# A change to a kernel

A Trainium2 kernel in raw Bass for eight cores. Each change is traced through the code before it is run; then its result is given, and at the end why.

## The inputs

From the reference program:

~~~python
kernel_name = 'mk_seq_postln_d1_jaxref_1024_094fe8'
~~~

The reference program's inputs, by name, type and shape, before any split over the cores:

~~~text
L0_attn_x: float32 [16, 2048, 1024]
L0_attn_in_proj_w: float32 [1024, 4096]
L0_attn_conv_w: float32 [2048, 1, 4]
L0_attn_conv_b: float32 [2048]
L0_attn_x_proj_w: float32 [2048, 96]
L0_attn_dt_proj_w: float32 [64, 2048]
L0_attn_dt_proj_b: float32 [2048]
L0_attn_A_log: float32 [2048, 16]
L0_attn_D: float32 [2048]
L0_attn_out_proj_w: float32 [2048, 1024]
L0_attn_fg_w: float32 [1024, 1024]
L0_attn_fg_b: float32 [1024]
L0_ffn_Wg: float32 [1024, 8]
L0_ffn_bg: float32 [8]
L0_ffn_We: float32 [1024, 1024]
L0_ffn_be: float32 [1024]
~~~

## The kernel

This version passes the check below. Parts that the changes do not touch are left out, as marked.

~~~python
import numpy as np
from contextlib import ExitStack
import concourse.bass as bass
import concourse.mybir as mybir
from concourse.ap import AP as RawAP
from concourse.bass_utils import run_bass_kernel_spmd
F32 = mybir.dt.float32
BF16 = mybir.dt.bfloat16
AF = mybir.ActivationFunctionType
ALU = mybir.AluOpType
D = 1024
DI = 2048
S = 2048
N = 16
DTR = 64
BLOC = 2
CS = 512
SH = 1024
NCORE = 8
NDC = DI // 128
NMC = D // 128
EPS = 1e-5
NIT = BLOC * (S // CS)
NG = 4
GN = N // NG
SEG = SH + 1
NSEG = BLOC * (S // SH)
NU = NSEG * NDC
def bcast(src_ap, parts, n):
    return RawAP(src_ap.tensor, src_ap.offset, [[0, parts], [1, n]])
def ap3(t, offset, dims):
    base = t[:, :]
    return RawAP(base.tensor, base.offset + offset, dims)
def wait(eng, sem, value):
    if value > 0:
        eng.wait_ge(sem, value)
class Chain:
    def __init__(self, eng, sem):
        self.eng, self.sem, self.n = eng, sem, 0
    def mark(self, ins):
        ins.then_inc(self.sem, 1)
        self.n += 1
    def settle(self):
        self.eng.wait_ge(self.sem, self.n)
def stage_c_order(k):
# ... lines 46 to 48 left out
    last = ["s0", "s1", "s2", "out"] if 2 <= k else []
# ... lines 50 to 57 left out
def build_nc():
    nc = bass.Bass("TRN2", target_bir_lowering=False)
    x_fm = nc.dram_tensor("x_fm", [BLOC, D, S], F32, kind="ExternalInput").ap()
    w_in = nc.dram_tensor("w_in", [D, 2 * DI], F32, kind="ExternalInput").ap()
    w_xp = nc.dram_tensor("w_xp", [DI, 96], F32, kind="ExternalInput").ap()
    w_dt = nc.dram_tensor("w_dt", [DTR, DI], F32, kind="ExternalInput").ap()
    w_out = nc.dram_tensor("w_out", [DI, D], F32, kind="ExternalInput").ap()
    w_fg = nc.dram_tensor("w_fg", [D, D], F32, kind="ExternalInput").ap()
    w_wg = nc.dram_tensor("w_wg", [D, 8], F32, kind="ExternalInput").ap()
    w_we = nc.dram_tensor("w_we", [D, D], F32, kind="ExternalInput").ap()
    conv_w = nc.dram_tensor("conv_w", [DI, 4], F32, kind="ExternalInput").ap()
    conv_b = nc.dram_tensor("conv_b", [DI], F32, kind="ExternalInput").ap()
    dt_b = nc.dram_tensor("dt_b", [DI], F32, kind="ExternalInput").ap()
    a_log = nc.dram_tensor("a_log", [DI, N], F32, kind="ExternalInput").ap()
    d_vec = nc.dram_tensor("d_vec", [DI], F32, kind="ExternalInput").ap()
    fg_b = nc.dram_tensor("fg_b", [D], F32, kind="ExternalInput").ap()
    bg = nc.dram_tensor("bg", [8], F32, kind="ExternalInput").ap()
    be = nc.dram_tensor("be", [D], F32, kind="ExternalInput").ap()
    out_fm = nc.dram_tensor("out_fm", [BLOC, D, S], F32,
                            kind="ExternalOutput").ap()
    u_hbm = nc.dram_tensor("u_hbm", [BLOC, NDC, 128, S], BF16, kind="Internal").ap()
    z_hbm = nc.dram_tensor("z_hbm", [BLOC, NDC, 128, S], BF16, kind="Internal").ap()
    y_hbm = nc.dram_tensor("y_hbm", [BLOC, NDC, 128, S], BF16, kind="Internal").ap()
    xdblb_hbm = nc.dram_tensor("xdblb_hbm", [32, BLOC * S], BF16, kind="Internal").ap()
    ident_hbm = nc.dram_tensor("ident_hbm", [128, 128], BF16, kind="Internal").ap()
    with ExitStack() as top:
        block = top.enter_context(nc.Block())
        def sem(name):
            return top.enter_context(nc.semaphore(name))
        def sb(name, shape, dt=F32, stack=top):
            return stack.enter_context(nc.sbuf_tensor(name, shape, dt))
        def ps(name, shape, stack=top):
            return stack.enter_context(nc.psum_tensor(name, shape, F32))
        warena = sb("warena", [128, 32832], BF16)
# ... lines 92 to 95 left out
        ident = sb("ident", [128, 128], BF16)
        ab = ExitStack()
        wxp = sb("wxp", [128, NDC * 96], BF16, ab)
        wdt = sb("wdt", [64, DI], BF16, ab)
        xdbl_b = sb("xdbl_b", [96, BLOC * S], BF16, ab)
        acol = sb("acol", [128, NDC * N], F32, ab)
        cw = sb("cw", [128, NDC * 4], F32, ab)
        cb = sb("cb", [128, NDC], F32, ab)
        dtbc = sb("dtbc", [128, NDC], F32, ab)
        dcol = sb("dcol", [128, NDC], F32, ab)
        hstate = sb("hstate", [128, NDC * N], F32, ab)
        def w_in_ap(kc, mc):
            return warena[:, kc * 4096 + mc * 128:kc * 4096 + (mc + 1) * 128]
        def w_out_ap(dc, mc):
            return warena[:, dc * 1024 + mc * 128:dc * 1024 + (mc + 1) * 128]
        def w_fg_ap(kc, mc):
            return warena[:, 16384 + kc * 1024 + mc * 128:
                          16384 + kc * 1024 + (mc + 1) * 128]
        def w_we_ap(kc, mc):
            return warena[:, 24576 + kc * 1024 + mc * 128:
                          24576 + kc * 1024 + (mc + 1) * 128]
        def w_wg_ap(kc):
            return warena[:, 32768 + kc * 8:32768 + (kc + 1) * 8]
        sa = ExitStack()
        wstage = sb("wstage", [128, 4096], F32, sa)
# ... lines 121 to 123 left out
        xs = [sb(f"xs{i}", [128, 8 * CS], F32, sa) for i in range(2)]
        xbb = [sb(f"xb{i}", [128, 8 * CS], BF16, sa) for i in range(2)]
# ... lines 126 to 130 left out
        xdbl = sb("xdbl", [96, BLOC * S], F32, sa)
        psA = [ps(f"psA{i}", [128, CS], sa) for i in range(4)]
        psX = ps("psX", [96, CS], sa)
        sa.close()
        st = ExitStack()
        dabg = [sb(f"dabg{i}", [128, GN * SEG], F32, st) for i in range(2)]
        dubg = sb("dubg", [128, GN * SEG], BF16, st)
        hbg = [sb(f"hbg{i}", [128, GN * SEG], BF16, st) for i in range(2)]
        prodg = [sb(f"prodg{i}", [128, GN * SH], BF16, st) for i in range(2)]
        dt32 = [sb(f"dt32{i}", [128, SH], F32, st) for i in range(2)]
        rawb = sb("rawb", [128, SH], F32, st)
        tmpb = sb("tmpb", [128, SH], F32, st)
        dub16 = [sb(f"dub16{i}", [128, SH], BF16, st) for i in range(2)]
        u_sb = [sb(f"usb{i}", [128, SH], BF16, st) for i in range(2)]
        z_sb = [sb(f"zsb{i}", [128, SH], BF16, st) for i in range(2)]
        y32 = sb("y32", [128, SH], F32, st)
        ybf = [sb(f"ybf{i}", [128, SH], BF16, st) for i in range(2)]
        psD = ps("psD", [128, SH], st)
        psY = ps("psY", [128, SH], st)
        st.close()
# ... lines 151 to 185 left out
        s_idld = sem("s_idld")
# ... lines 187 to 189 left out
        s_wdt = sem("s_wdt")
        s_vec = sem("s_vec")
# ... lines 192 to 203 left out
        s_xdbl = sem("s_xdbl")
        s_xdb = sem("s_xdb")
        s_bcst = sem("s_bcst")
        s_bc = sem("s_bc")
        s_uz = [sem("s_uz0"), sem("s_uz1")]
        s_dtmm = sem("s_dtmm")
        s_raw = sem("s_raw")
        s_min = sem("s_min")
        s_sp = sem("s_sp")
        s_dt = sem("s_dt")
        s_da = sem("s_da")
        s_scan = sem("s_scan")
        s_prod = sem("s_prod")
        s_ymm = sem("s_ymm")
        s_yd = sem("s_yd")
        s_y = sem("s_y")
        s_yst = [sem("s_yst0"), sem("s_yst1")]
        s_zero = sem("s_zero")
# ... lines 222 to 251 left out
        NST = 2 * NIT
        def sp_program(e):
# ... lines 254 to 257 left out
            e.dma_start(out=diag, in_=onebf[:, :],
                        allow_slow_non_contiguous=True).then_inc(s_iddg, 16)
            e.wait_ge(s_iddg, 16)
            e.dma_start(out=ident[:, :], in_=ident_hbm).then_inc(s_idld, 16)
            for kc in range(8):
                wait(e, s_wcast, kc)
# ... lines 264 to 268 left out
            e.wait_ge(s_wcast, 8)
            e.dma_start(out=wstage[0:64, 0:DI], in_=w_dt).then_inc(s_wdt, 16)
            for dc in range(NDC):
                d0, d1 = dc * 128, (dc + 1) * 128
                e.dma_start(out=alst[:, dc * 16:(dc + 1) * 16],
                            in_=a_log[d0:d1, :]).then_inc(s_vec, 16)
                e.dma_start(out=cw[:, dc * 4:(dc + 1) * 4],
                            in_=conv_w[d0:d1, :]).then_inc(s_vec, 16)
                e.dma_start(out=cb[:, dc:dc + 1],
                            in_=conv_b[d0:d1].unsqueeze(1)).then_inc(s_vec, 16)
                e.dma_start(out=dtbc[:, dc:dc + 1],
                            in_=dt_b[d0:d1].unsqueeze(1)).then_inc(s_vec, 16)
                e.dma_start(out=dcol[:, dc:dc + 1],
                            in_=d_vec[d0:d1].unsqueeze(1)).then_inc(s_vec, 16)
            for mc in range(NMC):
                m0, m1 = mc * 128, (mc + 1) * 128
                e.dma_start(out=fgbc[:, mc:mc + 1],
                            in_=fg_b[m0:m1].unsqueeze(1)).then_inc(s_vec2, 16)
                e.dma_start(out=bec[:, mc:mc + 1],
                            in_=be[m0:m1].unsqueeze(1)).then_inc(s_vec2, 16)
            e.dma_start(out=bgrep[:, :],
                        in_=bcast(bg.unsqueeze(0), 128, 8)).then_inc(s_vec2, 16)
            def load_x(it):
                b, sc = divmod(it, S // CS)
                par = it % 2
                xsb = xs[par][:, :]
                xfb = x_fm[b, :, sc * CS:sc * CS + CS]
                wait(e, s_xb, it - 1)
                e.dma_start(
                    out=RawAP(xsb.tensor, xsb.offset,
                              [[8 * CS, 128], [CS, 8], [1, CS]]),
                    in_=RawAP(xfb.tensor, xfb.offset,
                              [[S, 128], [128 * S, 8], [1, CS]])
                ).then_inc(s_x[par], 16)
# ... lines 303 to 328 left out
            e.wait_ge(s_xdb, 1)
            e.dma_start(out=xdblb_hbm[:, :], in_=xdbl_b[64:96, :]).then_inc(s_bcst, 16)
            e.wait_ge(s_bcst, 16)
            e.wait_ge(s_ust, 64 * NIT)
            e.wait_ge(s_zst, 64 * NIT)
            wab = warena[:, :]
            for seg in range(NSEG):
                b, sh = divmod(seg, S // SH)
                h0 = sh * SH
                col0 = b * S + h0
                e.wait_ge(s_in, 32 * NIT)
                wait(e, s_prod, NG * NDC * seg)
                for grp in range(4):
                    r0 = grp * 8
                    xh = xdblb_hbm[r0, col0:col0 + SH]
                    e.dma_start(
                        out=RawAP(wab.tensor, wab.offset + r0 * SH,
# ... lines 346 to 348 left out
                    ).then_inc(s_bc, 16)
                def load_uz(g):
                    dc, p = g % NDC, g % 2
                    wait(e, s_y, g - 1)
                    e.dma_start(out=u_sb[p][:, :],
                                in_=u_hbm[b, dc, :, h0:h0 + SH]).then_inc(s_uz[p], 16)
                    e.dma_start(out=z_sb[p][:, :],
                                in_=z_hbm[b, dc, :, h0:h0 + SH]).then_inc(s_uz[p], 16)
                load_uz(seg * NDC)
                for dc in range(NDC):
# ... lines 359 to 361 left out
                    e.wait_ge(s_y, g + 1)
                    e.dma_start(out=y_hbm[b, dc, :, h0:h0 + SH],
                                in_=ybf[g % 2][:, :]).then_inc(s_yst[g % 2], 16)
            for p in range(2):
                e.wait_ge(s_yst[p], 16 * (NU // 2))
            n = 0
            for dc in range(NDC):
# ... lines 369 to 418 left out
        def pe_program(e):
            for it in range(NIT):
# ... lines 421 to 423 left out
                for mc in range(32):
# ... lines 425 to 427 left out
                    if mc < 4 or mc >= 20:
                        wait(e, s_z, 16 * it + (mc - 19 if mc >= 20 else 0))
                    for kc in range(8):
                        mm = e.matmul(psA[mc % 4][:, :], w_in_ap(kc, mc),
                                      xbb[par][:, kc * CS:(kc + 1) * CS],
                                      start=(kc == 0), stop=(kc == 7))
                    mm.then_inc(s_in, 1)
                e.wait_ge(s_u, 16 * (it + 1))
                e.wait_ge(s_dvew, 1)
                wait(e, s_xdbl, it)
                for dc in range(NDC):
                    mm = e.matmul(psX[:, :], wxp[:, dc * 96:(dc + 1) * 96],
                                  ub[:, dc * CS:(dc + 1) * CS],
                                  start=(dc == 0), stop=(dc == NDC - 1))
                mm.then_inc(s_xp, 1)
            e.wait_ge(s_xdb, 1)
            e.wait_ge(s_z, 16 * NIT)
            e.wait_ge(s_idld, 16)
            def glue(g):
                seg, dc = divmod(g, NDC)
                col0 = seg * SH
                wait(e, s_raw, g)
                for hh in (0, 512):
                    mm = e.matmul(psD[:, hh:hh + 512],
                                  wdt[:, dc * 128:(dc + 1) * 128],
                                  xdbl_b[0:64, col0 + hh:col0 + hh + 512],
                                  start=True, stop=True)
                mm.then_inc(s_dtmm, 1)
            for seg in range(NSEG):
                glue(seg * NDC)
                for dc in range(NDC):
                    g = seg * NDC + dc
                    if dc + 1 < NDC:
                        glue(g + 1)
                    wait(e, s_yd, g)
                    for q in range(NG):
                        e.wait_ge(s_prod, g * NG + q + 1)
                        for j in range(GN):
                            for hh in (0, 512):
                                mm = e.matmul(psY[:, hh:hh + 512], ident[:, :],
                                              prodg[q % 2][:, j * SH + hh:
                                                           j * SH + hh + 512],
                                              start=(q == 0 and j == 0),
                                              stop=(q == NG - 1 and j == GN - 1))
                        mm.then_inc(s_ymm, 1)
            e.wait_ge(s_y, NU)
            e.wait_ge(s_k, 3)
            e.wait_ge(s_wc, NDC + 2 * NMC)
            pb = 0
            nstat = 0
            for k in range(NIT + 2):
                for kind, it, what in stage_c_order(k):
# ... lines 480 to 502 left out
                    elif what == "s0":
                        L = ln1[par]
# ... lines 505 to 558 left out
                    elif kind == "A" and what[0] == "e":
                        for mc in (what[1], what[1] + 1):
# ... lines 561 to 567 left out
                            for kc in range(NMC):
                                mm = e.matmul(psN[pp][:, :], w_we_ap(kc, mc),
                                              xlnb[:, kc * CS:(kc + 1) * CS],
                                              start=(kc == 0), stop=(kc == NMC - 1))
                            mm.then_inc(s_mme, 1)
        def act_program(e):
            own = Chain(e, s_act)
            e.wait_ge(s_vec, 16 * 5 * NDC)
            e.activation(out=acol[:, :], in_=alst[:, :],
                         func=AF.Exp).then_inc(s_aexp, 1)
            for it in range(NIT):
                for mc in range(32):
                    e.wait_ge(s_in, it * 32 + mc + 1)
                    if mc < 16:
                        xp = mc % 2
                        wait(e, s_conv, it * 16 + mc - 1)
                        e.activation(out=xi_pad[xp][:, 3:3 + CS], in_=psA[mc % 4][:, :],
                                     func=AF.Copy).then_inc(s_xi, 1)
                        for dc in ([mc - 1] if mc >= 1 else []) + ([15] if mc == 15 else []):
                            e.wait_ge(s_conv, it * 16 + dc + 1)
# ... lines 588 to 590 left out
                            e.activation(out=ub[:, dc * CS:(dc + 1) * CS],
                                         in_=cacc[dc % 2][:, :], func=AF.Silu,
                                         bias=cb[:, dc:dc + 1]).then_inc(s_u, 1)
                    else:
                        zc = mc - 16
                        if zc == 0:
                            wait(e, s_zst, 64 * it)
                        e.activation(out=z_all[:, zc * CS:(zc + 1) * CS],
                                     in_=psA[mc % 4][:, :],
                                     func=AF.Silu).then_inc(s_z, 1)
            e.wait_ge(s_xdb, 1)
            e.wait_ge(s_ust, 64 * NIT)
            e.wait_ge(s_zst, 64 * NIT)
            e.wait_ge(s_bcst, 16)
            e.wait_ge(s_zero, 2)
            def glue(g):
                dc = g % NDC
                e.wait_ge(s_dtmm, g + 1)
                wait(e, s_dt, g)
                e.activation(out=rawb[:, :], in_=psD[:, :], func=AF.Identity,
                             bias=dtbc[:, dc:dc + 1]).then_inc(s_raw, 1)
                e.wait_ge(s_min, g + 1)
                own.mark(e.activation(out=tmpb[:, :], in_=tmpb[:, :], func=AF.Exp))
                own.settle()
                e.activation(out=tmpb[:, :], in_=tmpb[:, :], func=AF.Ln,
                             bias=1.0).then_inc(s_sp, 1)
            def decays(g):
                dc, p = g % NDC, g % 2
                e.wait_ge(s_dt, g + 1)
                for q in range(NG):
                    wait(e, s_scan, g * NG + q - 1)
                    for j in range(GN):
                        n = q * GN + j
                        a = e.activation(
                            out=dabg[q % 2][:, j * SEG + 1:j * SEG + 1 + SH],
                            in_=dt32[p][:, :], func=AF.Exp,
                            scale=acol[:, dc * 16 + n:dc * 16 + n + 1])
                    a.then_inc(s_da, 1)
            for seg in range(NSEG):
                glue(seg * NDC)
                for dc in range(NDC):
                    g = seg * NDC + dc
                    if dc + 1 < NDC:
                        glue(g + 1)
                    decays(g)
            e.wait_ge(s_y, NU)
            e.wait_ge(s_vec2, 16 * (2 * NMC + 1))
            nstat = 0
            for k in range(NIT + 2):
                for kind, it, what in stage_c_order(k):
                    par = it % 2
                    if kind == "F" and what != "load":
# ... lines 643 to 646 left out
                        e.activation(out=fgb2[:, mh * CS:(mh + 1) * CS],
                                     in_=psF[pp][:, :], func=AF.Sigmoid,
                                     bias=fgbc[:, mc:mc + 1]).then_inc(s_fgm, 1)
                        e.activation(out=nfb[:, mh * CS:(mh + 1) * CS],
                                     in_=psN[pp][:, :],
# ... lines 652 to 665 left out
                    elif what == "sm1":
                        e.wait_ge(s_lg, it + 1)
                        e.activation(out=lgt[:, :], in_=lgt[:, :],
                                     func=AF.Exp).then_inc(s_ex, 1)
        def dve_program(e):
            own = Chain(e, s_dve)
            e.memset(ones32[:, :], 1.0).then_inc(s_const, 1)
            e.memset(ident[:, :], 0.0).then_inc(s_const, 1)
            e.memset(onebf[:, :], 1.0).then_inc(s_const, 1)
            for kc in range(8):
                e.wait_ge(s_win, 16 * (kc + 1))
                e.tensor_copy(warena[:, kc * 4096:(kc + 1) * 4096],
                              wstage[:, :]).then_inc(s_wcast, 1)
            e.wait_ge(s_wxp, 16 * NDC)
            e.tensor_copy(wxp[:, :], vstage[:, :]).then_inc(s_dvew, 1)
            e.wait_ge(s_wdt, 16)
            own.mark(e.tensor_copy(wdt[:, :], wstage[0:64, 0:DI]))
# ... lines 683 to 685 left out
            e.wait_ge(s_vec, 16 * 5 * NDC)
            for it in range(NIT):
# ... lines 688 to 694 left out
                e.tensor_copy(xbb[par][:, :], xs[par][:, :]).then_inc(s_xb, 1)
# ... lines 696 to 717 left out
                e.tensor_copy(xdbl[:, it * CS:(it + 1) * CS],
                              psX[:, :]).then_inc(s_xdbl, 1)
            e.wait_ge(s_xdbl, NIT)
            e.tensor_copy(xdbl_b[:, :], xdbl[:, :]).then_inc(s_xdb, 1)
            e.wait_ge(s_bcst, 16)
            e.wait_ge(s_ust, 64 * NIT)
            e.wait_ge(s_zst, 64 * NIT)
            e.memset(dabg[0][:, :], 0.0).then_inc(s_zero, 1)
            e.memset(dabg[1][:, :], 0.0).then_inc(s_zero, 1)
            def glue(g):
                p = g % 2
                e.wait_ge(s_raw, g + 1)
                e.tensor_scalar(tmpb[:, :], rawb[:, :], 30.0, None,
                                ALU.min).then_inc(s_min, 1)
                e.wait_ge(s_sp, g + 1)
                e.tensor_max(dt32[p][:, :], tmpb[:, :], rawb[:, :]).then_inc(s_dt, 1)
                e.wait_ge(s_uz[p], 32 * (g // 2 + 1))
                e.wait_ge(s_dt, g + 1)
                own.mark(e.tensor_tensor(dub16[p][:, :], dt32[p][:, :], u_sb[p][:, :],
                                         ALU.mult))
            def group(g, q):
                seg, dc = divmod(g, NDC)
                sh = seg % (S // SH)
                i, n0, gp, p = g * NG + q, q * GN, q % 2, g % 2
                icols = ap3(dubg, 0, [[GN * SEG, 128], [SEG, GN], [1, 1]])
                hcols = hstate[:, dc * 16 + n0:dc * 16 + n0 + GN]
                if sh == 0:
                    own.mark(e.memset(icols, 0.0))
                else:
                    own.mark(e.tensor_copy(icols, hcols))
                own.settle()
                own.mark(e.tensor_tensor(
                    ap3(dubg, 1, [[GN * SEG, 128], [SEG, GN], [1, SH]]),
                    ap3(dub16[p], 0, [[SH, 128], [0, GN], [1, SH]]),
                    ap3(warena, n0 * SH, [[32832, 128], [SH, GN], [1, SH]]),
                    ALU.mult))
                own.settle()
                e.wait_ge(s_da, i + 1)
                e.tensor_tensor_scan(hbg[gp][:, :], dabg[gp][:, :], dubg[:, :], 0.0,
                                     ALU.mult, ALU.add).then_inc(s_scan, 1)
                e.wait_ge(s_scan, i + 1)
                if sh == 0:
                    own.mark(e.tensor_copy(
                        hcols, ap3(hbg[gp], SH, [[GN * SEG, 128], [SEG, GN], [1, 1]])))
                    own.settle()
                wait(e, s_ymm, i - 1)
                e.tensor_tensor(
                    ap3(prodg[gp], 0, [[GN * SH, 128], [SH, GN], [1, SH]]),
                    ap3(hbg[gp], 1, [[GN * SEG, 128], [SEG, GN], [1, SH]]),
                    ap3(warena, 16384 + n0 * SH, [[32832, 128], [SH, GN], [1, SH]]),
                    ALU.mult).then_inc(s_prod, 1)
            for seg in range(NSEG):
                e.wait_ge(s_bc, 64 * (seg + 1))
                glue(seg * NDC)
                for dc in range(NDC):
                    g = seg * NDC + dc
                    p = g % 2
                    if dc + 1 < NDC:
                        glue(g + 1)
                    own.settle()
                    for q in range(NG):
                        group(g, q)
                    e.wait_ge(s_ymm, NG * (g + 1))
                    e.scalar_tensor_tensor(y32[:, :], u_sb[p][:, :],
                                           dcol[:, dc:dc + 1], psY[:, :],
                                           ALU.mult, ALU.add).then_inc(s_yd, 1)
                    e.wait_ge(s_yd, g + 1)
                    wait(e, s_yst[p], 16 * (g // 2))
                    e.tensor_tensor(ybf[p][:, :], y32[:, :], z_sb[p][:, :],
                                    ALU.mult).then_inc(s_y, 1)
            for p in range(2):
                e.wait_ge(s_yst[p], 16 * (NU // 2))
            e.wait_ge(s_ymm, NG * NU)
            e.wait_ge(s_da, NG * NU)
# ... lines 792 to 812 left out
            for k in range(NIT + 2):
                for kind, it, what in stage_c_order(k):
                    par = it % 2
                    L = ln1[par]
# ... lines 817 to 921 left out
_NC_CACHE = []
# ... lines 923 to 941 left out
        dt_b=np.ascontiguousarray(L0_attn_dt_proj_b, dtype=np.float32),
# ... lines 943 to 959 left out
~~~

## The check

Each version is built for the chip and then run in the instruction-level simulator with its race detector on. The run must end, and the outputs must be finite and agree with the reference within bounds. A version can fail by a data race, a semaphore race, a deadlock, NaN or inf, wrong values, a read of memory that it has not written, or a refusal by the build. The simulator fills memory that was never written with NaN and refuses most reads of bytes that still belong to an earlier tile.

## Change 1, to the kernel above

~~~diff
--- before.py
+++ after.py
@@ -23,9 +23,13 @@
 NIT = BLOC * (S // CS)
 NG = 4
 GN = N // NG
-SEG = SH + 1
+NTB = SH // 128
 NSEG = BLOC * (S // SH)
 NU = NSEG * NDC
+PPU = 4
+BTD = 1
+LAG = 6
+FIN = 8
 def bcast(src_ap, parts, n):
     return RawAP(src_ap.tensor, src_ap.offset, [[0, parts], [1, n]])
 def ap3(t, offset, dims):
@@ -96,12 +100,13 @@
         ident = sb("ident", [128, 128], BF16)
         ab = ExitStack()
         wxp = sb("wxp", [128, NDC * 96], BF16, ab)
-        wdt = sb("wdt", [64, DI], BF16, ab)
+        wdt = sb("wdt", [DTR + 2, DI], BF16, ab)
+        dtx = sb("dtx", [DTR + 2, BLOC * S], BF16, ab)
         xdbl_b = sb("xdbl_b", [96, BLOC * S], BF16, ab)
+        diagd = sb("diagd", [128, NDC * 256], BF16, ab)
         acol = sb("acol", [128, NDC * N], F32, ab)
         cw = sb("cw", [128, NDC * 4], F32, ab)
         cb = sb("cb", [128, NDC], F32, ab)
-        dtbc = sb("dtbc", [128, NDC], F32, ab)
         dcol = sb("dcol", [128, NDC], F32, ab)
         hstate = sb("hstate", [128, NDC * N], F32, ab)
         def w_in_ap(kc, mc):
@@ -121,6 +126,9 @@
         vstage = sb("vstage", [128, NDC * 96], F32, sa)
         alst = sb("alst", [128, NDC * N], F32, sa)
         onebf = sb("onebf", [128, 1], BF16, sa)
+        dtlo = sb("dtlo", [65, DI], BF16, sa)
+        dhi = sb("dhi", [128, NDC], BF16, sa)
+        dlo = sb("dlo", [128, NDC], BF16, sa)
         xs = [sb(f"xs{i}", [128, 8 * CS], F32, sa) for i in range(2)]
         xbb = [sb(f"xb{i}", [128, 8 * CS], BF16, sa) for i in range(2)]
         ub = sb("ub0", [128, NDC * CS], BF16, sa)
@@ -128,25 +136,24 @@
         xi_pad = [sb(f"xi_pad{i}", [128, CS + 3], BF16, sa) for i in range(2)]
         cacc = [sb(f"cacc{i}", [128, CS], BF16, sa) for i in range(2)]
         tailsb = sb("tailsb", [128, NDC * 3], BF16, sa)
-        xdbl = sb("xdbl", [96, BLOC * S], F32, sa)
         psA = [ps(f"psA{i}", [128, CS], sa) for i in range(4)]
         psX = ps("psX", [96, CS], sa)
         sa.close()
         st = ExitStack()
-        dabg = [sb(f"dabg{i}", [128, GN * SEG], F32, st) for i in range(2)]
-        dubg = sb("dubg", [128, GN * SEG], BF16, st)
-        hbg = [sb(f"hbg{i}", [128, GN * SEG], BF16, st) for i in range(2)]
-        prodg = [sb(f"prodg{i}", [128, GN * SH], BF16, st) for i in range(2)]
+        da = [sb(f"da{i}", [128, SH], F32, st) for i in range(3)]
+        bt = sb("bt", [128, NTB * N], BF16, st)
+        hb = [sb(f"hb{i}", [128, GN * SH], BF16, st) for i in range(2)]
+        prod = [sb(f"prod{i}", [128, GN * SH], BF16, st) for i in range(2)]
         dt32 = [sb(f"dt32{i}", [128, SH], F32, st) for i in range(2)]
-        rawb = sb("rawb", [128, SH], F32, st)
-        tmpb = sb("tmpb", [128, SH], F32, st)
-        dub16 = [sb(f"dub16{i}", [128, SH], BF16, st) for i in range(2)]
+        spx = sb("spx", [128, SH], F32, st)
+        du = sb("du", [128, SH], BF16, st)
+        dut = [sb(f"dut{i}", [128, NTB * 128], BF16, st) for i in range(2)]
         u_sb = [sb(f"usb{i}", [128, SH], BF16, st) for i in range(2)]
         z_sb = [sb(f"zsb{i}", [128, SH], BF16, st) for i in range(2)]
-        y32 = sb("y32", [128, SH], F32, st)
         ybf = [sb(f"ybf{i}", [128, SH], BF16, st) for i in range(2)]
         psD = ps("psD", [128, SH], st)
         psY = ps("psY", [128, SH], st)
+        psb = [ps(f"psb{i}", [128, SH], st) for i in range(2)]
         st.close()
         ab.close()
         sc_ = ExitStack()
@@ -202,23 +209,28 @@
         s_zst = sem("s_zst")
         s_xp = sem("s_xp")
         s_xdbl = sem("s_xdbl")
-        s_xdb = sem("s_xdb")
         s_bcst = sem("s_bcst")
-        s_bc = sem("s_bc")
+        s_dtlo = sem("s_dtlo")
+        s_lo = sem("s_lo")
+        s_diagd = sem("s_diagd")
+        s_bt = sem("s_bt")
+        s_crep = sem("s_crep")
+        s_diag = sem("s_diag")
         s_uz = [sem("s_uz0"), sem("s_uz1")]
         s_dtmm = sem("s_dtmm")
-        s_raw = sem("s_raw")
-        s_min = sem("s_min")
         s_sp = sem("s_sp")
         s_dt = sem("s_dt")
+        s_du = sem("s_du")
+        s_dut = [sem("s_dut0"), sem("s_dut1")]
+        s_bmm = sem("s_bmm")
         s_da = sem("s_da")
         s_scan = sem("s_scan")
+        s_hst = sem("s_hst")
         s_prod = sem("s_prod")
         s_ymm = sem("s_ymm")
-        s_yd = sem("s_yd")
+        s_ygrp = sem("s_ygrp")
         s_y = sem("s_y")
         s_yst = [sem("s_yst0"), sem("s_yst1")]
-        s_zero = sem("s_zero")
         s_wl = sem("s_wl")
         s_wc = sem("s_wc")
         s_k = sem("s_k")
@@ -268,6 +280,9 @@
                             in_=w_xp[dc * 128:(dc + 1) * 128, :]).then_inc(s_wxp, 16)
             e.wait_ge(s_wcast, 8)
             e.dma_start(out=wstage[0:64, 0:DI], in_=w_dt).then_inc(s_wdt, 16)
+            e.dma_start(out=wstage[64:65, 0:DI], in_=dt_b.unsqueeze(0)).then_inc(s_wdt, 16)
+            e.wait_ge(s_dtlo, 1)
+            e.dma_start(out=wdt[65:66, :], in_=dtlo[64:65, :]).then_inc(s_lo, 16)
             for dc in range(NDC):
                 d0, d1 = dc * 128, (dc + 1) * 128
                 e.dma_start(out=alst[:, dc * 16:(dc + 1) * 16],
@@ -276,8 +291,6 @@
                             in_=conv_w[d0:d1, :]).then_inc(s_vec, 16)
                 e.dma_start(out=cb[:, dc:dc + 1],
                             in_=conv_b[d0:d1].unsqueeze(1)).then_inc(s_vec, 16)
-                e.dma_start(out=dtbc[:, dc:dc + 1],
-                            in_=dt_b[d0:d1].unsqueeze(1)).then_inc(s_vec, 16)
                 e.dma_start(out=dcol[:, dc:dc + 1],
                             in_=d_vec[d0:d1].unsqueeze(1)).then_inc(s_vec, 16)
             for mc in range(NMC):
@@ -326,7 +339,7 @@
                         in_=RawAP(zab.tensor, zab.offset + d0 * CS,
                                   [[NDC * CS, 128], [CS, 4], [1, CS]])
                     ).then_inc(s_zst, 16)
-            e.wait_ge(s_xdb, 1)
+            e.wait_ge(s_xdbl, NIT)
             e.dma_start(out=xdblb_hbm[:, :], in_=xdbl_b[64:96, :]).then_inc(s_bcst, 16)
             e.wait_ge(s_bcst, 16)
             e.wait_ge(s_ust, 64 * NIT)
@@ -337,16 +350,19 @@
                 h0 = sh * SH
                 col0 = b * S + h0
                 e.wait_ge(s_in, 32 * NIT)
-                wait(e, s_prod, NG * NDC * seg)
-                for grp in range(4):
-                    r0 = grp * 8
-                    xh = xdblb_hbm[r0, col0:col0 + SH]
+                wait(e, s_diag, 4 * seg)
+                e.dma_start_transpose(
+                    out=ap3(bt, 0, [[NTB * N, 128], [N, NTB], [1, N]]),
+                    in_=xdblb_hbm[0:N, col0:col0 + SH]).then_inc(s_bt, 16)
+                wait(e, s_prod, PPU * NDC * seg)
+                for grp in range(2):
+                    xh = xdblb_hbm[N + 8 * grp, col0:col0 + SH]
                     e.dma_start(
-                        out=RawAP(wab.tensor, wab.offset + r0 * SH,
+                        out=RawAP(wab.tensor, wab.offset + 16384 + grp * 8 * SH,
                                   [[32832, 128], [SH, 8], [1, SH]]),
                         in_=RawAP(xh.tensor, xh.offset,
                                   [[0, 128], [BLOC * S, 8], [1, SH]])
-                    ).then_inc(s_bc, 16)
+                    ).then_inc(s_crep, 16)
                 def load_uz(g):
                     dc, p = g % NDC, g % 2
                     wait(e, s_y, g - 1)
@@ -354,14 +370,25 @@
                                 in_=u_hbm[b, dc, :, h0:h0 + SH]).then_inc(s_uz[p], 16)
                     e.dma_start(out=z_sb[p][:, :],
                                 in_=z_hbm[b, dc, :, h0:h0 + SH]).then_inc(s_uz[p], 16)
+                def store_y(g):
+                    e.wait_ge(s_y, g + 1)
+                    e.dma_start(out=y_hbm[b, g % NDC, :, h0:h0 + SH],
+                                in_=ybf[g % 2][:, :]).then_inc(s_yst[g % 2], 16)
+                def turn_du(g):
+                    p = g % 2
+                    e.wait_ge(s_du, g + 1)
+                    wait(e, s_bmm, N * (g - 1))
+                    e.dma_start_transpose(
+                        out=ap3(dut[p], 0, [[NTB * 128, 128], [128, NTB], [1, 128]]),
+                        in_=du[:, :]).then_inc(s_dut[p], 16)
                 load_uz(seg * NDC)
+                turn_du(seg * NDC)
                 for dc in range(NDC):
                     g = seg * NDC + dc
                     if dc + 1 < NDC:
                         load_uz(g + 1)
-                    e.wait_ge(s_y, g + 1)
-                    e.dma_start(out=y_hbm[b, dc, :, h0:h0 + SH],
-                                in_=ybf[g % 2][:, :]).then_inc(s_yst[g % 2], 16)
+                        turn_du(g + 1)
+                    store_y(g)
             for p in range(2):
                 e.wait_ge(s_yst[p], 16 * (NU // 2))
             n = 0
@@ -440,36 +467,68 @@
                                   ub[:, dc * CS:(dc + 1) * CS],
                                   start=(dc == 0), stop=(dc == NDC - 1))
                 mm.then_inc(s_xp, 1)
-            e.wait_ge(s_xdb, 1)
+            e.wait_ge(s_xdbl, NIT)
             e.wait_ge(s_z, 16 * NIT)
             e.wait_ge(s_idld, 16)
+            e.wait_ge(s_lo, 16)
+            e.wait_ge(s_diagd, 2)
             def glue(g):
                 seg, dc = divmod(g, NDC)
                 col0 = seg * SH
-                wait(e, s_raw, g)
+                wait(e, s_dt, g)
                 for hh in (0, 512):
                     mm = e.matmul(psD[:, hh:hh + 512],
                                   wdt[:, dc * 128:(dc + 1) * 128],
-                                  xdbl_b[0:64, col0 + hh:col0 + hh + 512],
+                                  dtx[:, col0 + hh:col0 + hh + 512],
                                   start=True, stop=True)
                 mm.then_inc(s_dtmm, 1)
+            def drive(i):
+                g, n = divmod(i, N)
+                seg = g // NDC
+                if n == 0:
+                    e.wait_ge(s_dut[g % 2], 16 * (g // 2 + 1))
+                if n % 4 == 0 and g % NDC == 0:
+                    e.wait_ge(s_diag, 4 * seg + n // 4 + 1)
+                wait(e, s_scan, i - 1)
+                for tb in range(NTB):
+                    mm = e.matmul(psb[i % 2][:, tb * 128:(tb + 1) * 128],
+                                  dut[g % 2][:, tb * 128:(tb + 1) * 128],
+                                  warena[:, (n * NTB + tb) * 128:(n * NTB + tb + 1) * 128],
+                                  start=True, stop=True)
+                mm.then_inc(s_bmm, 1)
+            def gather(i):
+                g, n = divmod(i, N)
+                if n == 0:
+                    wait(e, s_y, g)
+                if n % GN == 0:
+                    e.wait_ge(s_prod, i // GN + 1)
+                for hh in (0, 512):
+                    mm = e.matmul(psY[:, hh:hh + 512], ident[:, :],
+                                  prod[(i // GN) % 2][:, (n % GN) * SH + hh:
+                                                      (n % GN) * SH + hh + 512],
+                                  start=(n == 0), stop=False)
+                mm.then_inc(s_ymm, 1)
+                if n == N - 1:
+                    dc = g % NDC
+                    for part in range(2):
+                        for hh in (0, 512):
+                            mm = e.matmul(psY[:, hh:hh + 512],
+                                          diagd[:, dc * 256 + part * 128:
+                                                dc * 256 + part * 128 + 128],
+                                          u_sb[g % 2][:, hh:hh + 512],
+                                          start=False, stop=(part == 1),
+                                          skip_group_check=True)
+                    mm.then_inc(s_ygrp, 1)
             for seg in range(NSEG):
+                first, last = seg * NDC * N, (seg + 1) * NDC * N
                 glue(seg * NDC)
-                for dc in range(NDC):
-                    g = seg * NDC + dc
-                    if dc + 1 < NDC:
-                        glue(g + 1)
-                    wait(e, s_yd, g)
-                    for q in range(NG):
-                        e.wait_ge(s_prod, g * NG + q + 1)
-                        for j in range(GN):
-                            for hh in (0, 512):
-                                mm = e.matmul(psY[:, hh:hh + 512], ident[:, :],
-                                              prodg[q % 2][:, j * SH + hh:
-                                                           j * SH + hh + 512],
-                                              start=(q == 0 and j == 0),
-                                              stop=(q == NG - 1 and j == GN - 1))
-                        mm.then_inc(s_ymm, 1)
+                for i in range(first, last + LAG):
+                    if i < last:
+                        if i % N == 8 and i // N + 1 < (seg + 1) * NDC:
+                            glue(i // N + 1)
+                        drive(i)
+                    if i - LAG >= first:
+                        gather(i - LAG)
             e.wait_ge(s_y, NU)
             e.wait_ge(s_k, 3)
             e.wait_ge(s_wc, NDC + 2 * NMC)
@@ -572,7 +631,7 @@
                             mm.then_inc(s_mme, 1)
         def act_program(e):
             own = Chain(e, s_act)
-            e.wait_ge(s_vec, 16 * 5 * NDC)
+            e.wait_ge(s_vec, 16 * 4 * NDC)
             e.activation(out=acol[:, :], in_=alst[:, :],
                          func=AF.Exp).then_inc(s_aexp, 1)
             for it in range(NIT):
@@ -598,41 +657,41 @@
                         e.activation(out=z_all[:, zc * CS:(zc + 1) * CS],
                                      in_=psA[mc % 4][:, :],
                                      func=AF.Silu).then_inc(s_z, 1)
-            e.wait_ge(s_xdb, 1)
+            e.wait_ge(s_xdbl, NIT)
             e.wait_ge(s_ust, 64 * NIT)
             e.wait_ge(s_zst, 64 * NIT)
             e.wait_ge(s_bcst, 16)
-            e.wait_ge(s_zero, 2)
             def glue(g):
-                dc = g % NDC
                 e.wait_ge(s_dtmm, g + 1)
                 wait(e, s_dt, g)
-                e.activation(out=rawb[:, :], in_=psD[:, :], func=AF.Identity,
-                             bias=dtbc[:, dc:dc + 1]).then_inc(s_raw, 1)
-                e.wait_ge(s_min, g + 1)
-                own.mark(e.activation(out=tmpb[:, :], in_=tmpb[:, :], func=AF.Exp))
+                own.mark(e.activation(out=spx[:, :], in_=psD[:, :], func=AF.Exp))
                 own.settle()
-                e.activation(out=tmpb[:, :], in_=tmpb[:, :], func=AF.Ln,
+                e.activation(out=spx[:, :], in_=spx[:, :], func=AF.Ln,
                              bias=1.0).then_inc(s_sp, 1)
-            def decays(g):
-                dc, p = g % NDC, g % 2
-                e.wait_ge(s_dt, g + 1)
-                for q in range(NG):
-                    wait(e, s_scan, g * NG + q - 1)
-                    for j in range(GN):
-                        n = q * GN + j
-                        a = e.activation(
-                            out=dabg[q % 2][:, j * SEG + 1:j * SEG + 1 + SH],
-                            in_=dt32[p][:, :], func=AF.Exp,
-                            scale=acol[:, dc * 16 + n:dc * 16 + n + 1])
-                    a.then_inc(s_da, 1)
             for seg in range(NSEG):
+                sh = seg % (S // SH)
                 glue(seg * NDC)
                 for dc in range(NDC):
                     g = seg * NDC + dc
-                    if dc + 1 < NDC:
-                        glue(g + 1)
-                    decays(g)
+                    e.wait_ge(s_dt, g + 1)
+                    for n in range(N):
+                        i = g * N + n
+                        wait(e, s_scan, i - 2)
+                        e.activation(out=da[i % 3][:, :], in_=dt32[g % 2][:, :],
+                                     func=AF.Exp,
+                                     scale=acol[:, dc * 16 + n:dc * 16 + n + 1]
+                                     ).then_inc(s_da, 1)
+                        if n == 8 and dc + 1 < NDC:
+                            glue(g + 1)
+                        if sh == 0 and (n % GN == 3 and n > 3 or n == N - 1):
+                            for q in ([n // GN - 1] if n < N - 1 else [2, 3]):
+                                Q = g * NG + q
+                                e.wait_ge(s_scan, Q * GN + GN)
+                                e.activation(
+                                    out=hstate[:, dc * 16 + q * GN:dc * 16 + (q + 1) * GN],
+                                    in_=ap3(hb[Q % 2], SH - 1,
+                                            [[GN * SH, 128], [SH, GN], [1, 1]]),
+                                    func=AF.Copy).then_inc(s_hst, 1)
             e.wait_ge(s_y, NU)
             e.wait_ge(s_vec2, 16 * (2 * NMC + 1))
             nstat = 0
@@ -679,11 +738,28 @@
             e.wait_ge(s_wxp, 16 * NDC)
             e.tensor_copy(wxp[:, :], vstage[:, :]).then_inc(s_dvew, 1)
             e.wait_ge(s_wdt, 16)
-            own.mark(e.tensor_copy(wdt[:, :], wstage[0:64, 0:DI]))
+            own.mark(e.tensor_copy(wdt[0:64, :], wstage[0:64, 0:DI]))
+            e.wait_ge(s_wdt, 32)
+            own.mark(e.tensor_copy(wdt[64:65, :], wstage[64:65, 0:DI]))
+            own.settle()
+            e.tensor_tensor(dtlo[64:65, :], wstage[64:65, 0:DI], wdt[64:65, :],
+                            ALU.subtract).then_inc(s_dtlo, 1)
+            own.mark(e.memset(dtx[64:66, :], 1.0))
             e.wait_ge(s_aexp, 1)
             own.mark(e.tensor_scalar_mul(acol[:, :], acol[:, :], -1.0))
             own.settle()
-            e.wait_ge(s_vec, 16 * 5 * NDC)
+            e.wait_ge(s_vec, 16 * 4 * NDC)
+            own.mark(e.tensor_copy(dhi[:, :], dcol[:, :]))
+            own.settle()
+            own.mark(e.tensor_tensor(dlo[:, :], dcol[:, :], dhi[:, :], ALU.subtract))
+            own.settle()
+            e.wait_ge(s_idld, 16)
+            for part, half in enumerate((dhi, dlo)):
+                e.tensor_tensor(
+                    ap3(diagd, part * 128, [[NDC * 256, 128], [256, NDC], [1, 128]]),
+                    ap3(ident, 0, [[128, 128], [0, NDC], [1, 128]]),
+                    ap3(half, 0, [[NDC, 128], [1, NDC], [0, 128]]),
+                    ALU.mult).then_inc(s_diagd, 1)
             for it in range(NIT):
                 b, sc = divmod(it, S // CS)
                 s0, par = sc * CS, it % 2
@@ -715,80 +791,83 @@
                             own.mark(t)
                     t.then_inc(s_conv, 1)
                 e.wait_ge(s_xp, it + 1)
-                e.tensor_copy(xdbl[:, it * CS:(it + 1) * CS],
-                              psX[:, :]).then_inc(s_xdbl, 1)
-            e.wait_ge(s_xdbl, NIT)
-            e.tensor_copy(xdbl_b[:, :], xdbl[:, :]).then_inc(s_xdb, 1)
+                e.tensor_copy(dtx[0:DTR, it * CS:(it + 1) * CS],
+                              psX[0:DTR, :])
+                e.tensor_copy(xdbl_b[DTR:96, it * CS:(it + 1) * CS],
+                              psX[DTR:96, :]).then_inc(s_xdbl, 1)
             e.wait_ge(s_bcst, 16)
             e.wait_ge(s_ust, 64 * NIT)
             e.wait_ge(s_zst, 64 * NIT)
-            e.memset(dabg[0][:, :], 0.0).then_inc(s_zero, 1)
-            e.memset(dabg[1][:, :], 0.0).then_inc(s_zero, 1)
             def glue(g):
                 p = g % 2
-                e.wait_ge(s_raw, g + 1)
-                e.tensor_scalar(tmpb[:, :], rawb[:, :], 30.0, None,
-                                ALU.min).then_inc(s_min, 1)
                 e.wait_ge(s_sp, g + 1)
-                e.tensor_max(dt32[p][:, :], tmpb[:, :], rawb[:, :]).then_inc(s_dt, 1)
+                wait(e, s_da, N * (g - 1))
+                e.scalar_tensor_tensor(dt32[p][:, :], spx[:, :], 30.0, psD[:, :],
+                                       ALU.min, ALU.max).then_inc(s_dt, 1)
                 e.wait_ge(s_uz[p], 32 * (g // 2 + 1))
+                if g > 0:
+                    e.wait_ge(s_dut[1 - p], 16 * ((g + 1) // 2))
                 e.wait_ge(s_dt, g + 1)
-                own.mark(e.tensor_tensor(dub16[p][:, :], dt32[p][:, :], u_sb[p][:, :],
-                                         ALU.mult))
-            def group(g, q):
-                seg, dc = divmod(g, NDC)
-                sh = seg % (S // SH)
-                i, n0, gp, p = g * NG + q, q * GN, q % 2, g % 2
-                icols = ap3(dubg, 0, [[GN * SEG, 128], [SEG, GN], [1, 1]])
-                hcols = hstate[:, dc * 16 + n0:dc * 16 + n0 + GN]
-                if sh == 0:
-                    own.mark(e.memset(icols, 0.0))
-                else:
-                    own.mark(e.tensor_copy(icols, hcols))
-                own.settle()
-                own.mark(e.tensor_tensor(
-                    ap3(dubg, 1, [[GN * SEG, 128], [SEG, GN], [1, SH]]),
-                    ap3(dub16[p], 0, [[SH, 128], [0, GN], [1, SH]]),
-                    ap3(warena, n0 * SH, [[32832, 128], [SH, GN], [1, SH]]),
-                    ALU.mult))
-                own.settle()
-                e.wait_ge(s_da, i + 1)
-                e.tensor_tensor_scan(hbg[gp][:, :], dabg[gp][:, :], dubg[:, :], 0.0,
-                                     ALU.mult, ALU.add).then_inc(s_scan, 1)
-                e.wait_ge(s_scan, i + 1)
-                if sh == 0:
-                    own.mark(e.tensor_copy(
-                        hcols, ap3(hbg[gp], SH, [[GN * SEG, 128], [SEG, GN], [1, 1]])))
-                    own.settle()
-                wait(e, s_ymm, i - 1)
+                e.tensor_tensor(du[:, :], dt32[p][:, :], u_sb[p][:, :],
+                                ALU.mult).then_inc(s_du, 1)
+            def finish(g):
+                p = g % 2
+                e.wait_ge(s_ygrp, g + 1)
+                wait(e, s_yst[p], 16 * (g // 2))
+                e.tensor_tensor(ybf[p][:, :], psY[:, :], z_sb[p][:, :],
+                                ALU.mult).then_inc(s_y, 1)
+            def weigh(Q):
+                n0 = (Q % NG) * GN
+                if Q % NG == 0 and Q // NG % NDC == 0:
+                    e.wait_ge(s_crep, 32 * (Q // NG // NDC + 1))
+                e.wait_ge(s_scan, (Q + 1) * GN)
+                wait(e, s_ymm, GN * (Q - 1))
                 e.tensor_tensor(
-                    ap3(prodg[gp], 0, [[GN * SH, 128], [SH, GN], [1, SH]]),
-                    ap3(hbg[gp], 1, [[GN * SEG, 128], [SEG, GN], [1, SH]]),
-                    ap3(warena, 16384 + n0 * SH, [[32832, 128], [SH, GN], [1, SH]]),
+                    prod[Q % 2][:, :], hb[Q % 2][:, :],
+                    warena[:, 16384 + n0 * SH:16384 + (n0 + GN) * SH],
                     ALU.mult).then_inc(s_prod, 1)
             for seg in range(NSEG):
-                e.wait_ge(s_bc, 64 * (seg + 1))
+                b, sh = divmod(seg, S // SH)
+                e.wait_ge(s_bt, 16 * BTD * (seg + 1))
+                wait(e, s_bmm, seg * NDC * N)
+                for q in range(NG):
+                    e.tensor_tensor(
+                        ap3(warena, q * GN * NTB * 128,
+                            [[32832, 128], [NTB * 128, GN], [128, NTB], [1, 128]]),
+                        ap3(ident, 0, [[128, 128], [0, GN], [0, NTB], [1, 128]]),
+                        ap3(bt, q * GN, [[NTB * N, 128], [1, GN], [N, NTB], [0, 128]]),
+                        ALU.mult).then_inc(s_diag, 1)
                 glue(seg * NDC)
                 for dc in range(NDC):
                     g = seg * NDC + dc
-                    p = g % 2
-                    if dc + 1 < NDC:
-                        glue(g + 1)
-                    own.settle()
-                    for q in range(NG):
-                        group(g, q)
-                    e.wait_ge(s_ymm, NG * (g + 1))
-                    e.scalar_tensor_tensor(y32[:, :], u_sb[p][:, :],
-                                           dcol[:, dc:dc + 1], psY[:, :],
-                                           ALU.mult, ALU.add).then_inc(s_yd, 1)
-                    e.wait_ge(s_yd, g + 1)
-                    wait(e, s_yst[p], 16 * (g // 2))
-                    e.tensor_tensor(ybf[p][:, :], y32[:, :], z_sb[p][:, :],
-                                    ALU.mult).then_inc(s_y, 1)
+                    if sh == 1:
+                        e.wait_ge(s_hst, (b + 1) * NDC * NG)
+                    for n in range(N):
+                        i = g * N + n
+                        Q = i // GN
+                        if n == 12 and dc + 1 < NDC:
+                            glue(g + 1)
+                        if n % GN == 0:
+                            wait(e, s_prod, Q - 1)
+                            if sh == 0:
+                                wait(e, s_hst, b * NDC * NG + dc * NG + n // GN - 1)
+                        e.wait_ge(s_bmm, i + 1)
+                        e.wait_ge(s_da, i + 1)
+                        col = dc * 16 + n
+                        e.tensor_tensor_scan(
+                            hb[Q % 2][:, (n % GN) * SH:(n % GN + 1) * SH],
+                            da[i % 3][:, :], psb[i % 2][:, :],
+                            hstate[:, col:col + 1] if sh else 0.0,
+                            ALU.mult, ALU.add).then_inc(s_scan, 1)
+                        if n % GN == GN - 1:
+                            weigh(Q)
+                        if n == FIN and dc > 0:
+                            finish(g - 1)
+                finish(seg * NDC + NDC - 1)
             for p in range(2):
                 e.wait_ge(s_yst[p], 16 * (NU // 2))
-            e.wait_ge(s_ymm, NG * NU)
-            e.wait_ge(s_da, NG * NU)
+            e.wait_ge(s_ymm, N * NU)
+            e.wait_ge(s_da, N * NU)
             n = 0
             for dc in range(NDC):
                 e.wait_ge(s_wl, 16 * (n + 1))
~~~

### Trace

1. Hunks in order.
- Constants: `SEG` goes; `NTB`=8, `PPU`=4, `BTD`=1, `LAG`=6, `FIN`=8 arrive.
- Long-lived buffers: `wdt` grows to 66 rows; `dtx` and `diagd` are new; `dtbc` goes.
- Stage A: `dtlo`, `dhi`, `dlo` are new; `xdbl` goes.
- Scan stage: `da[3]`, `bt`, `hb[2]`, `prod[2]`, `spx`, `du`, `dut[2]`, and PSUM `psb[2]`.
- Semaphores: `s_xdb`, `s_bc`, `s_raw`, `s_min`, `s_yd`, `s_zero` go; `s_dtlo`, `s_lo`, `s_diagd`, `s_bt`, `s_crep`, `s_diag`, `s_du`, `s_dut`, `s_bmm`, `s_hst`, `s_ygrp` arrive.
- SP: a bias row load, a low-part copy, transposes of B and of `du`.
- PE: `drive(i)` and `gather(i)`, with gather `LAG` trips behind.
- ACT: softplus straight from `psD`, one decay per state, `hstate` saves.
- DVE: bias split, `diagd`, diagonal matrices in `warena`, one scan per state, `weigh`, `finish`.

2. Bias rows. SP issues two DMAs in a row on `s_wdt`, rows 0:64 and row 64. DVE first does `e.wait_ge(s_wdt, 16)` and reads rows 0:64. Can the second DMA help meet the 16? The Trainium skill's DMA page says that when two DMAs in flight share a semaphore, early engine completions of the later one can fill the count of the earlier. No printed wait separates the issues. So this wait may pass early: a possible semaphore race. The second wait, for 32, is the total and is sound.

3. Bias producers. `wdt[64:65]` is written after the 32; `own.settle()` precedes the subtraction into `dtlo`; SP waits `s_dtlo` 1 and copies to `wdt[65:66]`; PE waits `s_lo` 16. `dtx[64:66]` is set to 1.0 by DVE and settled before the loop. All 66 rows of both matmul operands are therefore written, and the contraction length matches.

4. PSUM. `psD`, `psY` and two `psb` tensors of 128 × 1024 fp32 take 2+2+4 = 8 banks, which fits. The eight 128-column matmuls of `drive` each use start=True in two banks. Does a later start spoil an earlier block? It clears bits, not data, and nothing accumulates into those blocks afterwards, so the data stays. `gather` starts each half of `psY` once, at n=0, and the diagonal terms add onto it.

5. SBUF. Stage A loses 16384 bytes per partition and gains about 4160; the long-lived set gains about 16320, a net growth of about 4 KiB. Printed stage-A tensors, with the `z_all` row of 16384 bytes inferred from its access pattern, sum to roughly 113,850; the `ab` stack is 34,176; `warena` and `ident` are 65,920. That is near 213,950 before lines 92 to 95. The usable figure is given as approximately 208 KiB (212,992). The declaration of `z_all` and the constants are left out, so the exact total cannot be formed. Space stays an open risk.

6. Softplus glue. PE writes `psD` after `wait(e, s_dt, g)`. ACT reads it into `spx`; DVE reads `spx` and `psD` after `s_sp` and raises `s_dt`. ACT's next glue waits `s_dt`, so `spx` is not overwritten early. `dt32[p]` is reused after `s_da` reaches N*(g-1), the last decay of unit g-2. For g=2 that is 16, which is unit 0 complete.

7. `du` turns. For g=1 DVE waits `s_dut[0]` ≥ 16, the turn of unit 0; for g=2, `s_dut[1]` ≥ 16. SP waits `s_bmm` ≥ N*(g-1) before rewriting `dut[p]`. Both reuses close. All these transposes are issued from SP, so the one-stream rule holds.

8. `hb` and `hstate`. DVE at dc=0, n=12 waits `s_hst` ≥ 2; ACT saved q=0 at n=7 and q=1 at n=11, giving 2. At dc=1, n=0 the requirement is 3, and ACT supplies 3 and then 4 at n=15. ACT's wait there is `s_scan` 12 then 16, with da 0..15 already issued. No cycle here.

9. First unit through PE and DVE. PE `drive(i)` waits `s_scan` ≥ i-1. At i=21, `drive(21)` is followed by `gather(15)`, which raises `s_ygrp` to 1. It needs `s_prod` 4, from the weigh after scan 15, and gets it. So unit 0's sum is complete.

10. Next trip, i=22: `drive(22)` raises `s_bmm` to 23, then `gather(16)` runs. With g=1, n=0 its first wait is `wait(e, s_y, g)`, that is `s_y` ≥ 1. Who raises `s_y` to 1? Only `finish(0)`. DVE calls it at `if n == FIN and dc > 0`, in unit 1 at n=8, placed after the scan of i=24.

11. Can DVE reach that point? Scan 22 waits `s_bmm` ≥ 23 and passes. Scan 23 waits `e.wait_ge(s_bmm, i + 1)` = 24, which only `drive(23)` provides. `drive(23)` comes in PE's program after `gather(16)`. PE is held at `s_y` ≥ 1, DVE at `s_bmm` ≥ 24. The last matmul done belongs to i=22, while the finish needs i=24.

12. Could another path break the cycle? The trailing `finish(seg * NDC + NDC - 1)` lies after the whole dc loop and serves only the last unit. ACT feeds decays but cannot raise `s_y` or `s_bmm`. SP's `store_y(0)` waits on `s_y` 1 too. PE's wait sits in its instruction stream ahead of `drive(23)`, so later matmuls do not overtake it. The cycle depends on no timing: the first `gather` of unit 1 follows drive n=6, and the finish follows scan n=8.

13. Weighing. The `gather(16)` / `finish(0)` cycle is certain from printed lines on every schedule. The shared `s_wdt` count is met earlier in time and may race, and the space total rests on left-out lines. The forecast is that the run stops in segment 0, unit 1, with PE waiting on `s_y` and DVE on `s_bmm`.

Verdict before the run: it deadlocks (chance of passing: 3 in 100).

### Result

The version was refused by the build.

~~~text
AssertionError: ran out of SBUF while allocating tensor cacc0 (dt.bfloat16[128, 512]); need 1024B, have 858B (base=228486, top=229344)
  line 1008, in kernel: _NC_CACHE.append(build_nc())
  line 137, in build_nc: cacc = [sb(f"cacc{i}", [128, CS], BF16, sa) for i in range(2)]
  line 92, in sb: return stack.enter_context(nc.sbuf_tensor(name, shape, dt))
~~~

## Trying a fix

cacc0 needs 1024 B and 858 remain between base 228486 and top 229344. With cacc1 and tailsb (96 B) the request ends at about 230,650, about 1,300 B too high. Step 5 left this open. The line `dtlo` spends 4096 B per partition on one row. Row 64 of `xdbl_b` can hold it until the first copy from `psX`, if DVE waits `s_lo` first. The Trainium skill's DMA page asks 32-byte alignment of transposes; 8 bytes of padding, `stpad`, go in before `da0` as a precaution. Steps 2 and 11 hold too: the first `s_wdt` wait must ask for 32, and `FIN` must be at most `LAG`, 6.

~~~diff
--- before.py
+++ after.py
@@ -30,5 +30,5 @@
 BTD = 1
 LAG = 6
-FIN = 8
+FIN = 6
 def bcast(src_ap, parts, n):
     return RawAP(src_ap.tensor, src_ap.offset, [[0, parts], [1, n]])
@@ -127,5 +127,4 @@
         alst = sb("alst", [128, NDC * N], F32, sa)
         onebf = sb("onebf", [128, 1], BF16, sa)
-        dtlo = sb("dtlo", [65, DI], BF16, sa)
         dhi = sb("dhi", [128, NDC], BF16, sa)
         dlo = sb("dlo", [128, NDC], BF16, sa)
@@ -141,4 +140,5 @@
         sa.close()
         st = ExitStack()
+        sb("stpad", [128, 4], BF16, st)
         da = [sb(f"da{i}", [128, SH], F32, st) for i in range(3)]
         bt = sb("bt", [128, NTB * N], BF16, st)
@@ -283,5 +283,5 @@
             e.dma_start(out=wstage[64:65, 0:DI], in_=dt_b.unsqueeze(0)).then_inc(s_wdt, 16)
             e.wait_ge(s_dtlo, 1)
-            e.dma_start(out=wdt[65:66, :], in_=dtlo[64:65, :]).then_inc(s_lo, 16)
+            e.dma_start(out=wdt[65:66, :], in_=xdbl_b[64:65, 0:DI]).then_inc(s_lo, 16)
             for dc in range(NDC):
                 d0, d1 = dc * 128, (dc + 1) * 128
@@ -738,10 +738,9 @@
             e.wait_ge(s_wxp, 16 * NDC)
             e.tensor_copy(wxp[:, :], vstage[:, :]).then_inc(s_dvew, 1)
-            e.wait_ge(s_wdt, 16)
+            e.wait_ge(s_wdt, 32)
             own.mark(e.tensor_copy(wdt[0:64, :], wstage[0:64, 0:DI]))
-            e.wait_ge(s_wdt, 32)
             own.mark(e.tensor_copy(wdt[64:65, :], wstage[64:65, 0:DI]))
             own.settle()
-            e.tensor_tensor(dtlo[64:65, :], wstage[64:65, 0:DI], wdt[64:65, :],
+            e.tensor_tensor(xdbl_b[64:65, 0:DI], wstage[64:65, 0:DI], wdt[64:65, :],
                             ALU.subtract).then_inc(s_dtlo, 1)
             own.mark(e.memset(dtx[64:66, :], 1.0))
@@ -755,4 +754,5 @@
             own.settle()
             e.wait_ge(s_idld, 16)
+            e.wait_ge(s_lo, 16)
             for part, half in enumerate((dhi, dlo)):
                 e.tensor_tensor(
~~~

Stage A now ends at about 226,560, below 229344. SP issues the copy on `s_lo` before anything that waits for DVE's loop, so the new DVE wait closes no cycle. With `FIN` at 6, finish(0) follows scan 22, which needs only `drive(22)`, placed before `gather(16)`; its `s_ygrp` comes at trip 21. The risks left are the shapes that the transposes accept, an undiscovered race and the left-out lines. Chance of passing: 66 in 100.

The patched version stopped with an error in the simulator.

~~~text
RuntimeError: Attempt to read from psum tensor psY but that data is in the middle of an accumulation group. 
~~~

### A second try, on top of the first

The run shows that the build faults are gone: the kernel is built and now stops in the simulator on a second fault that the space fault hid. The message names `psY`, read in the middle of an accumulation group. Its only reader is `finish`, after `s_ygrp`, and the next unit's `gather` waits `s_y`, so no newer group is open. `gather` opens each half at n=0 and passes `stop=False` for all sixteen states. The only stops are those of the diagonal matmuls with part 1, which carry `skip_group_check=True`. Those stops likely do not reach the group record, so both halves stay open. One repair is to give each group one counted stop on its last matmul. Dropping the flag does so; the old kernel closed `psY` in that form. `psb` and `psD` close every write.

~~~diff
--- before.py
+++ after.py
@@ -517,6 +517,5 @@
                                                 dc * 256 + part * 128 + 128],
                                           u_sb[g % 2][:, hh:hh + 512],
-                                          start=False, stop=(part == 1),
-                                          skip_group_check=True)
+                                          start=False, stop=(part == 1))
                     mm.then_inc(s_ygrp, 1)
             for seg in range(NSEG):
~~~

Each half of `psY` becomes one ordinary group: a start at n=0, fifteen more states, two diagonal terms, and the stop on part 1 before `s_ygrp`. Removing the flag turns the group check on instead of stepping round it, and the written columns match exactly. The values stay the same. Space and waits do not change. A later race or a wrong value in the scan, hidden until now, is the main risk. Chance of passing: 80 in 100.

The patched version passed the check.

The run confirms that closing `psY` without the flag, on top of the first patch, passes the check; it was not run on a chip. The first patch removes the build refusal. The second only quiets the check: it leaves every matmul, operand, start and stop as it was, and a stop has no observable effect on the hardware. Together they give up nothing of the change. No run tested `stpad`, the `s_wdt` wait or `FIN = 6` alone. "must ask for 32" is too strong: a semaphore per DMA would serve too.

## Why change 1 failed

The deciding rule is capacity: all tensors alive together share one partition's bytes, and a tensor of few rows is still charged its row size on every partition. The Trainium skill's SBUF page gives about 208 KiB usable after the descriptor scratch.

`dtx` and `diagd` add 8192 each and `dtbc` frees 64, so the `ab` stack grows by 16320. In stage A `dtlo`, `dhi` and `dlo` add 4160 and `xdbl` frees 16384. Net growth is 4096, exactly what `dtlo` costs. Before the change, stage A fitted with about 2,800 bytes to spare.

The second fault follows a rule of the check: a PSUM accumulation group opened without `skip_group_check` must be closed by a stop that its record counts before another engine reads it. Before the change the last identity matmul of each half carried that stop without the flag. The change moved it to the flagged diagonal matmuls.

On a chip. The build refuses this version, so no program exists and nothing reaches a chip.

The trace in hindsight. Step 5 went wrong at its close. It summed the tensors to about 213,950, set that beside 212,992, and still called space an open risk because lines were left out. Left-out tensors can only add. The sum, recounted as 213,934 with `z_all` at the 16384 bytes its access pattern implies, already exceeds the quoted limit by 942. A build refusal comes before any run, so it had to rank first; step 13 ranked a run-time cycle above it. Without `dtlo` the same sum is 209,838, which fits.

Step 4 checked the data and the bits of `psY`, but not where its group closes. It passed over `skip_group_check=True`, and the first try's run stopped there.

Steps 9 to 12 hold against the code, though no run reached that deadlock. In the patched version `FIN = 6` puts `finish(0)` after scan 22, whose drive precedes `gather(16)`.

Step 2's early count on `s_wdt` is likely a true race, not run either. The patched version waits for 32 before either copy.

To carry over. When a change adds on-chip buffers, sum the bytes per partition of the tensors alive together, charging a tensor of few rows its full row size; if the printed part alone exceeds the limit, forecast a build refusal ahead of any run-time fault. Then check that each accumulation group opened without `skip_group_check` is closed by a stop that the simulator counts before it is read; this is a rule of the check, since the hardware allows a synchronised read in the middle of a group.
